# A change to a kernel

A Trainium2 kernel in raw Bass. Each change is traced through the code before it is run; then its result is given, and at the end why.

## The inputs

The reference program's inputs, by name, type and shape:

~~~text
x: float32 [3327, 128]
adj: float32 [3327, 3327]
L0_gnn_W: float32 [128, 128]
L0_gnn_a: float32 [64, 1]
L0_gnn_gamma: float32 [128]
L0_gnn_beta: float32 [128]
L0_ffn_Wq_pk: float32 [128, 1024]
L0_ffn_pk_keys: float32 [2, 128, 8, 64]
L0_ffn_Wq: float32 [128, 1024]
L0_ffn_keys_table: float32 [131072, 128]
L0_ffn_values_table: float32 [131072, 128]
L0_ffn_Wo: float32 [1024, 128]
~~~

## The kernel

This version passes the check below. Parts that the changes do not touch are left out, as marked.

~~~python
from contextlib import ExitStack
import concourse.bass as bass
from concourse import mybir
P = 128
ALU = mybir.AluOpType
ACT = mybir.ActivationFunctionType
AX_X = mybir.AxisListType.X
F32 = mybir.dt.float32
U32 = mybir.dt.uint32
LN_EPS = 1e-05
ALPHA = 0.2
NEG_INF = -9000000000000000.0
CAUSAL_NEG = -3.0e38
REMOVED = -3.4e38
TOPK = 16
RECTS = [(0, 1, 16), (1, 1, 8), (2, 2, 5), (4, 4, 3), (8, 8, 1)]
NCAND = sum(r * c for _, r, c in RECTS)
def build(nc, x, adj, gnn_w, a_src, a_dst, gamma, beta, wqpk_t, pk_t, wq, kv_table, wo, out):
    N = adj.shape[1]
    T = x.shape[1]
    NP = T * P
    GH = a_src.shape[1]
    HD = P // GH
    NH = wo.shape[1]
    NUM_KV = kv_table.shape[0] // NH
    NK = pk_t.shape[2]
    DK = pk_t.shape[0]
    CH = (T + 3) // 4
    SCALE = float(P) ** -0.5
    PAIRS = T // 2
    assert T % 2 == 0 and (T - 1) * P < N <= NP
    def width(b):
        return min(P, N - b * P)
    def chunk(c):
        return min(512, NP - c * 512)
    ACT_CHUNKS = [0, 1, 2, 3, 4, 5]
    DVE_CHUNKS = [c for c in range(CH) if c not in ACT_CHUNKS]
    chunks = [t // 4 + 1 for t in range(T)]
    chunk0 = [sum(chunks[:t]) for t in range(T)]
    CPH = sum(chunks)
    assert CPH % 2 == 0
    with ExitStack() as ctx:
        def sb(name, shape, dt=F32):
            return ctx.enter_context(nc.sbuf_tensor(name, shape, dt))
        def sem(name):
            return ctx.enter_context(nc.semaphore(name))
        ps = ctx.enter_context(nc.psum_tensor("ps", [P, 8, 512], F32))
        ident = sb("ident", [P, P])
        causal = sb("causal", [P, P])
# ... lines 50 to 60 left out
        wq_head = sb("wq_head", [P, P])
        xres = sb("xres", [P, T, P])
        xT = sb("xT", [P, NP])
        kT = sb("kT", [P, NP])
        v_sb = sb("v_sb", [P, T, P])
        big = sb("big", [P, 2 * NP + GH * NP + 4 * 512])
# ... lines 67 to 78 left out
        cand = sb("cand", [P, 2, NCAND])
        cand_rest = sb("cand_rest", [P, NCAND])
        fin_val = sb("fin_val", [P, TOPK])
        fin_pos = sb("fin_pos", [P, TOPK], U32)
        fin_neg = sb("fin_neg", [P, 1])
        hit = sb("hit", [P, TOPK, NCAND])
        row_f = sb("row_f", [P, TOPK])
        row_no = sb("row_no", [P, 2, TOPK], U32)
        wexp = sb("wexp", [P, TOPK])
        wsum = sb("wsum", [P, 1])
        wrec = sb("wrec", [P, 1])
        wts = sb("wts", [P, 2, TOPK])
        smax = sb("smax", [P, CH + 1])
        nmax = sb("nmax", [P, 1])
        rpart = sb("rpart", [P, CH])
        rtot = sb("rtot", [P, 1])
        rrec = sb("rrec", [P, 1])
# ... lines 96 to 100 left out
        rows_sb = big[:, 0:2 * TOPK * 256].rearrange("p (b k n) -> p b k n", b=2, k=TOPK)
        o1 = 2 * TOPK * 256
        diag = big[:, o1:o1 + TOPK * P].rearrange("p (k n) -> p k n", k=TOPK)
        o2 = o1 + TOPK * P
        pt_sb = big[:, o2:o2 + 1024].rearrange("p (b n) -> p b n", b=2)
        o3 = o2 + 1024
        k_tok = big[:, o3:o3 + P]
        qT = big[:, o3 + P:o3 + 2 * P]
        oT = big[:, o3 + 2 * P:o3 + 3 * P]
        prob = z_sb[:, 0, :]
        s_flat = s_sb[:, :, :].rearrange("p t h -> p (t h)")
        v_flat = v_sb[:, :, :].rearrange("p t n -> p (t n)")
        xres_flat = xres[:, :, :].rearrange("p t n -> p (t n)")
        wq_flat = wq_sb[:, :, :].rearrange("p h n -> p (h n)")
        wo_flat = wo_sb[:, :, :].rearrange("p h n -> p (h n)")
# ... lines 116 to 147 left out
        fin_ready = sem("fin_ready")
        wexp_ready = sem("wexp_ready")
        rows_no_ready = sem("rows_no_ready")
        rows_in = [sem("rows_in0"), sem("rows_in1")]
        pool_tick = sem("pool_tick")
        dve_tick = sem("dve_tick")
        diag_ready = sem("diag_ready")
        kv_ps = sem("kv_ps")
        kv_staged = sem("kv_staged")
        kT_ps = sem("kT_ps")
        kT_ready = sem("kT_ready")
        q_ps = sem("q_ps")
        q_ready = sem("q_ready")
        s_ps = sem("s_ps")
        s_read = sem("s_read")
        nmax_ready = sem("nmax_ready")
        exp_done = sem("exp_done")
        pt_ps = sem("pt_ps")
        pt_ready = sem("pt_ready")
        o_ps = sem("o_ps")
        o_ready = sem("o_ready")
        y_ps = sem("y_ps")
        y_added = sem("y_added")
        out_done = sem("out_done")
        block = ctx.enter_context(nc.Block())
        B_SC, B_KV, B_S, B_T, B_O, B_M = 0, 1, 2, 4, 6, 7
        F_XT, F_H, F_HT = 0, CH, 2 * CH
        F_WC = 3 * CH
        F_S = F_WC + (2 * NH + 3) // 4
        F_D = F_S + 1
        F_END = F_D + GH * CH
# ... lines 179 to 195 left out
        def need_emptied(eng, f):
            if f >= 1:
                eng.wait_ge(emptied[0], (f + 1) // 2)
            if f >= 2:
                eng.wait_ge(emptied[1], f // 2)
        @block.sync
        def _(sp):
            sp.dma_start(xres[:], x).then_inc(x_in, 16)
            for dst, src in ((w_sb[:], gnn_w), (asrc_sb[:], a_src), (adst_sb[:], a_dst), (gamma_sb[:], gamma),
                             (beta_sb[:], beta), (wqpk_sb, wqpk_t), (pk_sb, pk_t), (wq_sb[:], wq), (wo_sb[:], wo)):
                sp.dma_start(dst, src).then_inc(weights_in, 16)
            need_emptied(sp, F_S)
            for b in range(2):
                sp.dma_start(adj_sb[:, b, 0:N], adj[b * P:(b + 1) * P, :]).then_inc(adj_in[b], 16)
            with sp.Fori(1, PAIRS) as i:
                for b in range(2):
                    sp.wait_ge(adj_used, 2 * i + b - 1)
                    sp.dma_start(adj_sb[:, b, 0:N], adj[bass.ds(i * (2 * P) + b * P, P), :]).then_inc(adj_in[b], 16)
            sp.wait_ge(y_added, T * NH)
            sp.dma_start(out.rearrange("(t p) c -> p t c", p=P), xres[:]).then_inc(out_done, 16)
            sp.wait_ge(out_done, 16)
        @block.gpsimd
        def _(pool):
            nc.gpsimd.memset(ident[:], 0.0).then_inc(pool_own, 1)
            nc.gpsimd.memset(causal[:], 0.0).then_inc(pool_own, 1)
            pool.wait_ge(pool_own, 2)
            nc.gpsimd.affine_select(out=ident[:], in_=ident[:], compare_op=ALU.not_equal, fill=1.0, base=0,
                                    pattern=[[-1, P]], channel_multiplier=1).then_inc(consts, 1)
            nc.gpsimd.affine_select(out=causal[:], in_=causal[:], compare_op=ALU.is_ge, fill=CAUSAL_NEG, base=0,
                                    pattern=[[-1, P]], channel_multiplier=1).then_inc(consts, 1)
            nc.gpsimd.iota(cand_no[:], pattern=[[1, NCAND]], base=0, channel_multiplier=0,
                           allow_small_or_imprecise_dtypes=True).then_inc(consts, 1)
            nc.gpsimd.iota(head_base[:], pattern=[[NUM_KV // 2, NH]], base=0, channel_multiplier=0,
                           allow_small_or_imprecise_dtypes=True).then_inc(consts, 1)
            def gather(i, t):
                b = t % 2
                pool.wait_ge(rows_no_ready, i * T + t + 1)
                pool.sem_inc(pool_tick, 1)
                if not (t < 2 and isinstance(i, int) and i == 0):
                    pool.wait_ge(kv_ps, i * T + t - 1)
                    pool.sem_inc(pool_tick, 1)
                for k in range(TOPK):
                    nc.gpsimd.indirect_dma_start(rows_sb[:, b, k, :], None, kv_table[:, :],
                                                 bass.IndirectOffsetOnAxis(ap=row_no[:, b, k:k + 1], axis=0)
                                                 ).then_inc(rows_in[b], 16)
            for t in range(2):
                gather(0, t)
            def head(i, last):
                for t in range(2, T):
                    gather(i, t)
                if not last:
                    for t in range(2):
                        gather(i + 1, t)
            head(0, False)
            with pool.Fori(1, NH - 1) as i:
                head(i, False)
            head(NH - 1, True)
        @block.tensor
        def _(pe):
            def room(f):
                if f >= 8:
                    pe.wait_ge(emptied[f % 2], (f - 8) // 2 + 1)
# ... lines 258 to 303 left out
                def turn(c):
                    for j in range(chunk(c) // P):
                        m = 4 * c + j
                        w = width(m)
                        mm = pe.transpose(ps[0:w, c % 4, j * P:(j + 1) * P], z_sb[:, b, m * P:m * P + w], ident[:])
                    mm.then_inc(gt_ps, 1)
# ... lines 310 to 342 left out
            pe.wait_ge(x3T_act, CH)
            def scores(i, t):
                if not (t == 0 and isinstance(i, int) and i == 0):
                    pe.wait_ge(scores_read, i * T + t)
                pe.matmul(ps[:, B_SC, 0:2 * NK], xT[:, t * P:(t + 1) * P],
                          wc_pairs[:, bass.ds(i * 2 * NK, 2 * NK)], start=True, stop=True).then_inc(scores_ready, 1)
            def attend(i, t, ahead):
                u = i * T + t
                if t == 0:
                    pe.wait_ge(wq_ready, i + 1)
                pe.matmul(ps[:, B_O, 0:P], wq_head[:], xT[:, t * P:(t + 1) * P], start=True, stop=True).then_inc(q_ps, 1)
                pe.wait_ge(diag_ready, u + 1)
                pe.wait_ge(rows_in[t % 2], (i * (T // 2) + t // 2 + 1) * (16 * TOPK))
                if not (t == 0 and isinstance(i, int) and i == 0):
                    pe.wait_ge(kv_staged, 2 * u)
                for k in range(TOPK):
                    mm = pe.matmul(ps[:, B_KV, 0:256], diag[:, k, :], rows_sb[:, t % 2, k, :],
                                   start=(k == 0), stop=(k == TOPK - 1))
                mm.then_inc(kv_ps, 1)
                if ahead is not None:
                    scores(*ahead)
                pe.wait_ge(kv_staged, 2 * u + 2)
                if not (t == 0 and isinstance(i, int) and i == 0):
                    pe.wait_ge(y_added, u)
                pe.transpose(ps[:, B_M, P:2 * P], k_tok, ident[:]).then_inc(kT_ps, 1)
                pe.wait_ge(q_ready, u + 1)
                pe.wait_ge(kT_ready, u + 1)
                for c in range(chunks[t]):
                    g = chunk0[t] + c
                    if not (g < 2 and isinstance(i, int) and i == 0):
                        pe.wait_ge(s_read, i * CPH + g - 1)
                    w = min(512, (t + 1) * P - c * 512)
                    pe.matmul(ps[:, B_S + g % 2, 0:w], qT, kT[:, c * 512:c * 512 + w], start=True, stop=True).then_inc(s_ps, 1)
                def turn(c):
                    pe.wait_ge(exp_done, i * CPH + chunk0[t] + c + 1)
                    w = min(4, t + 1 - 4 * c)
                    for j in range(w):
                        mm = pe.transpose(ps[:, B_T + (chunk0[t] + c) % 2, j * P:(j + 1) * P],
                                          prob[:, (4 * c + j) * P:(4 * c + j + 1) * P], ident[:])
                    mm.then_inc(pt_ps, 1)
                turn(0)
                for c in range(chunks[t]):
                    if c + 1 < chunks[t]:
                        turn(c + 1)
                    pe.wait_ge(pt_ready, i * CPH + chunk0[t] + c + 1)
                    for j in range(min(4, t + 1 - 4 * c)):
                        m = 4 * c + j
                        mm = pe.matmul(ps[:, B_O, 0:P], v_sb[:, m, :], pt_sb[:, (chunk0[t] + c) % 2, j * P:(j + 1) * P],
                                       start=(m == 0), stop=(m == t))
                mm.then_inc(o_ps, 1)
                pe.wait_ge(o_ready, u + 1)
                pe.matmul(ps[:, B_M, 2 * P:3 * P], oT, wo_flat[:, bass.ds(i * P, P)], start=True, stop=True).then_inc(y_ps, 1)
            for t in range(3):
                scores(0, t)
            def head(i, last):
                for t in range(T):
                    attend(i, t, (i, t + 3) if t + 3 < T else None if last else (i + 1, t + 3 - T))
            head(0, False)
            with pe.Fori(1, NH - 1) as i:
                head(i, False)
            head(NH - 1, True)
        @block.scalar
        def _(act):
            act.wait_ge(var_ready, 1)
            nc.scalar.activation(stat[:, 2, :], stat[:, 1, :], ACT.Sqrt, bias=eps[:], scale=1.0 / P).then_inc(std_ready, 1)
            for f in range(0, F_END, 2):
                dst, w = prologue_fill(f)
                act.wait_ge(filled, f + 1)
                nc.scalar.copy(dst, ps[:, f % 8, 0:w]).then_inc(emptied[0], 1)
            def softmax(it, u):
                n = it * 8 + u
                b = u % 2
                act.wait_ge(z_ready, n + 1)
                act.wait_ge(negc_ready, n + 1)
                nc.scalar.activation(z_sb[:, b, 0:N], z_sb[:, b, 0:N], ACT.Exp, bias=negc[:, b:b + 1],
                                     accum_out=rsum[:, b:b + 1]).then_inc(p_ready, 1)
            def copies(it, u):
                n = it * 8 + u
                for j, c in enumerate(ACT_CHUNKS):
                    act.wait_ge(gt_ps, n * CH + c + 1)
                    nc.scalar.copy(gpt4[:, c % 4, 0:chunk(c)], ps[:, c % 4, 0:chunk(c)]).then_inc(gt_act, 1)
            need_emptied(act, F_END)
            softmax(0, 0)
            for u in range(1, 8):
                softmax(0, u)
                copies(0, u - 1)
            with act.Fori(1, PAIRS) as it:
                for u in range(8):
                    softmax(it, u)
                    if u == 0:
                        copies(it - 1, 7)
                    else:
                        copies(it, u - 1)
            copies(PAIRS - 1, 7)
            for k in range(2):
                act.wait_ge(var_ready, 2 + k)
                nc.scalar.activation(stat[:, 2, :], stat[:, 1, :], ACT.Sqrt, bias=eps[:], scale=1.0 / P).then_inc(std_ready, 1)
            for c in range(CH):
                act.wait_ge(x3_ps, c + 1)
                nc.scalar.copy(xT[:, c * 512:c * 512 + chunk(c)], ps[:, c % 2, 0:chunk(c)]).then_inc(x3T_act, 1)
            def weights(i, t):
                act.wait_ge(fin_ready, i * T + t + 1)
                nc.scalar.activation(wexp[:], fin_val[:], ACT.Exp, bias=fin_neg[:], accum_out=wsum[:]).then_inc(wexp_ready, 1)
            def attend(i, t, ahead):
                u = i * T + t
                if t == 0:
                    if not (isinstance(i, int) and i == 0):
                        act.wait_ge(q_ps, u)
                        act.sem_inc(act_tick, 1)
                    nc.scalar.copy(wq_head[:], wq_flat[:, bass.ds(i * P, P)]).then_inc(wq_ready, 1)
                act.wait_ge(q_ps, u + 1)
                nc.scalar.copy(qT, ps[:, B_O, 0:P]).then_inc(q_ready, 1)
                if ahead is not None:
                    weights(*ahead)
                act.wait_ge(kv_ps, u + 1)
                nc.scalar.copy(k_tok, ps[:, B_KV, 0:P]).then_inc(kv_staged, 1)
                nc.scalar.copy(v_sb[:, t, :], ps[:, B_KV, P:2 * P]).then_inc(kv_staged, 1)
                act.wait_ge(nmax_ready, u + 1)
                for c in range(chunks[t] + 1):
                    if c < chunks[t]:
                        w = min(512, (t + 1) * P - c * 512)
                        nc.scalar.activation(prob[:, c * 512:c * 512 + w], prob[:, c * 512:c * 512 + w], ACT.Exp,
                                             bias=nmax[:], accum_out=rpart[:, c:c + 1]).then_inc(exp_done, 1)
                    if c >= 1:
                        g = chunk0[t] + c - 1
                        w = min(512, (t + 1) * P - (c - 1) * 512)
                        act.wait_ge(pt_ps, i * CPH + g + 1)
                        nc.scalar.copy(pt_sb[:, g % 2, 0:w], ps[:, B_T + g % 2, 0:w]).then_inc(pt_ready, 1)
                act.wait_ge(o_ps, u + 1)
                nc.scalar.copy(oT, ps[:, B_O, 0:P]).then_inc(o_ready, 1)
            weights(0, 0)
            weights(0, 1)
            def head(i, last):
                for t in range(T):
                    attend(i, t, (i, t + 2) if t + 2 < T else None if last else (i + 1, t + 2 - T))
            head(0, False)
            with act.Fori(1, NH - 1) as i:
                head(i, False)
            head(NH - 1, True)
        @block.vector
        def _(dve):
            own = [0]
            def mark(ins):
                own[0] += 1
                ins.then_inc(dve_own, 1)
                return own[0]
            def after(n):
                dve.wait_ge(dve_own, n)
            def restart():
                after(own[0])
                dve.sem_clear(dve_own)
                own[0] = 0
            def bc(ap):
                return ap.unsqueeze(2).to_broadcast([P, T, P])
# ... lines 497 to 516 left out
            def mask_row(it, u):
                tt = u // GH
                dve.wait_ge(adj_in[tt], it * 16 + 16)
                return mark(nc.vector.tensor_scalar(adj_sb[:, tt, 0:N], adj_sb[:, tt, 0:N], 0.0, NEG_INF,
                                                    ALU.is_le, ALU.mult))
# ... lines 522 to 580 left out
            def top16(dst, idx, src, spare, first_done=None):
                a = mark(nc.vector.max(dst[:, 0:8], src))
                after(a)
                b = mark(nc.vector.max_index(idx[:, 0:8], dst[:, 0:8], src))
                c = mark(nc.vector.match_replace(spare, dst[:, 0:8], src, REMOVED))
                after(c)
                d = mark(nc.vector.max(dst[:, 8:16], spare))
                after(d)
                return mark(nc.vector.max_index(idx[:, 8:16], dst[:, 8:16], spare))
            def choose(i, t):
                u = i * T + t
                dve.wait_ge(scores_ready, u + 1)
                dve.sem_inc(dve_tick, 1)
                for half in range(2):
                    top16(top_val[:, half, 0, :], top_idx[:, half, :], ps[:, B_SC, half * NK:(half + 1) * NK], rest[:, half, :])
                after(own[0])
                dve.sem_inc(scores_read, 1)
                a = mark(nc.vector.tensor_scalar(top_val[:, 0, 1, :], top_idx[:, 0, :], hb_flat[:, bass.ds(i, 1)], None, ALU.add))
                b = mark(nc.vector.tensor_scalar(top_val[:, 1, 1, :], top_idx[:, 1, :], float(NK), None, ALU.mult))
                after(b)
                at = 0
                for i0, r, c in RECTS:
                    a0 = top_val[:, 0, :, i0:i0 + r].unsqueeze(3).to_broadcast([P, 2, r, c])
                    a1 = top_val[:, 1, :, 0:c].unsqueeze(2).to_broadcast([P, 2, r, c])
                    o = cand[:, :, at:at + r * c].rearrange("p k (r c) -> p k r c", r=r)
                    if r == 1:
                        a0 = top_val[:, 0, :, i0:i0 + 1].to_broadcast([P, 2, c])
                        a1 = top_val[:, 1, :, 0:c]
                        o = cand[:, :, at:at + c]
                    elif c == 1:
                        a0 = top_val[:, 0, :, i0:i0 + r]
                        a1 = top_val[:, 1, :, 0:1].to_broadcast([P, 2, r])
                        o = cand[:, :, at:at + r]
                    d = mark(nc.vector.tensor_tensor(o, a0, a1, ALU.add))
                    at += r * c
                after(d)
                if not (isinstance(i, int) and i == 0 and t == 0):
                    dve.wait_ge(wexp_ready, u)
                    dve.sem_inc(dve_tick, 1)
                top16(fin_val, fin_pos, cand[:, 0, :], cand_rest[:])
                after(own[0])
                nc.vector.tensor_scalar(fin_neg[:], fin_val[:, 0:1], -1.0, None, ALU.mult).then_inc(fin_ready, 1)
                after(mark(nc.vector.tensor_tensor(hit[:], fin_pos[:].unsqueeze(2).to_broadcast([P, TOPK, NCAND]),
                                                   cand_no[:].unsqueeze(1).to_broadcast([P, TOPK, NCAND]), ALU.is_equal)))
                after(mark(nc.vector.tensor_tensor(hit[:], hit[:], cand[:, 1, :].unsqueeze(1).to_broadcast([P, TOPK, NCAND]),
                                                   ALU.mult)))
                after(mark(nc.vector.tensor_reduce(row_f[:], hit[:], AX_X, ALU.add)))
                if not (isinstance(i, int) and i == 0 and t < 2):
                    dve.wait_ge(rows_in[t % 2], (i * (T // 2) + t // 2) * (16 * TOPK))
                nc.vector.tensor_copy(row_no[:, t % 2, :], row_f[:]).then_inc(rows_no_ready, 1)
                dve.wait_ge(wexp_ready, u + 1)
                after(mark(nc.vector.reciprocal(wrec[:], wsum[:])))
                after(mark(nc.vector.tensor_scalar(wts[:, t % 2, :], wexp[:], wrec[:, 0:1], None, ALU.mult)))
                restart()
            def spread(i, t):
                u = i * T + t
                if not (isinstance(i, int) and i == 0 and t == 0):
                    dve.wait_ge(kv_ps, u)
                nc.vector.tensor_tensor(diag, ident[:].unsqueeze(1).to_broadcast([P, TOPK, P]),
                                        wts[:, t % 2, :].unsqueeze(2).to_broadcast([P, TOPK, P]), ALU.mult).then_inc(diag_ready, 1)
            def attend(i, t, ahead, nxt):
                u = i * T + t
                if ahead is not None:
                    choose(*ahead)
                dve.wait_ge(kT_ps, u + 1)
                nc.vector.tensor_copy(kT[:, t * P:(t + 1) * P], ps[:, B_M, P:2 * P]).then_inc(kT_ready, 1)
                for c in range(chunks[t]):
                    g = chunk0[t] + c
                    w = min(512, (t + 1) * P - c * 512)
                    last = c == chunks[t] - 1
                    dve.wait_ge(s_ps, i * CPH + g + 1)
                    if last and w > P:
                        w -= P
                        mark(nc.vector.tensor_scalar(prob[:, c * 512:c * 512 + w], ps[:, B_S + g % 2, 0:w], SCALE, None,
                                                     ALU.mult, ALU.max, accum_out=smax[:, c:c + 1]))
                    elif not last:
                        nc.vector.tensor_scalar(prob[:, c * 512:c * 512 + w], ps[:, B_S + g % 2, 0:w], SCALE, None,
                                                ALU.mult, ALU.max, accum_out=smax[:, c:c + 1]).then_inc(s_read, 1)
                    else:
                        w = 0
                    if last:
                        k = c + (w > 0)
                        dve.sem_inc(dve_tick, 1)
                        nc.vector.tensor_tensor_reduce(
                            out=prob[:, t * P:(t + 1) * P], in0=ps[:, B_S + g % 2, w:w + P], in1=causal[:], scale=SCALE,
                            scalar=-3.4e38, op0=ALU.add, op1=ALU.max, accum_out=smax[:, k:k + 1]).then_inc(s_read, 1)
                dve.wait_ge(s_read, i * CPH + chunk0[t] + chunks[t])
                after(own[0]) if own[0] else None
                mark(nc.vector.tensor_reduce(rtot[:], smax[:, 0:k + 1], AX_X, ALU.max))
                after(own[0])
                nc.vector.tensor_scalar(nmax[:], rtot[:], -1.0, None, ALU.mult).then_inc(nmax_ready, 1)
                if nxt is not None:
                    spread(*nxt)
                dve.wait_ge(exp_done, i * CPH + chunk0[t] + chunks[t])
                after(mark(nc.vector.tensor_reduce(rtot[:], rpart[:, 0:chunks[t]], AX_X, ALU.add)))
                after(mark(nc.vector.reciprocal(rrec[:], rtot[:])))
                dve.wait_ge(y_ps, u + 1)
                row = xres_flat[:, t * P:(t + 1) * P]
                nc.vector.scalar_tensor_tensor(out=row, in0=ps[:, B_M, 2 * P:3 * P], scalar=rrec[:, 0:1], in1=row,
                                               op0=ALU.mult, op1=ALU.add).then_inc(y_added, 1)
                dve.wait_ge(y_added, u + 1)
                dve.sem_inc(dve_tick, 1)
                restart()
            choose(0, 0)
            choose(0, 1)
            spread(0, 0)
            def head(i, last):
                for t in range(T):
                    attend(i, t, (i, t + 2) if t + 2 < T else None if last else (i + 1, t + 2 - T),
                           (i, t + 1) if t + 1 < T else None if last else (i + 1, 0))
            head(0, False)
            with dve.Fori(1, NH - 1) as i:
                head(i, False)
            head(NH - 1, True)
def kernel(x, adj, L0_gnn_W, L0_gnn_a, L0_gnn_gamma, L0_gnn_beta, L0_ffn_Wq_pk, L0_ffn_pk_keys, L0_ffn_Wq,
           L0_ffn_keys_table, L0_ffn_values_table, L0_ffn_Wo):
    import numpy as np
    import concourse.bacc as bacc
    from concourse.bass_utils import run_bass_kernel_spmd
    n, d = np.shape(x)
    tiles = -(-n // P)
    xp = np.zeros((tiles * P, d), np.asarray(x).dtype)
    xp[:n] = x
    xp = np.ascontiguousarray(xp.reshape(tiles, P, d).transpose(1, 0, 2))
    adjp = np.zeros((tiles * P, n), np.asarray(adj).dtype)
    adjp[:n] = adj
    a = np.asarray(L0_gnn_a)[:, 0]
    hd = a.shape[0] // 2
    gh = d // hd
    a_src = np.zeros((d, gh), a.dtype)
    a_dst = np.zeros((d, gh, P), a.dtype)
    for h in range(gh):
        a_src[h * hd:(h + 1) * hd, h] = a[:hd]
        a_dst[h * hd:(h + 1) * hd, h, :] = a[hd:, None]
    gamma = np.ascontiguousarray(np.broadcast_to(np.asarray(L0_gnn_gamma)[None, :], (P, d)))
    beta = np.ascontiguousarray(np.broadcast_to(np.asarray(L0_gnn_beta)[None, :], (P, d)))
    pk = np.asarray(L0_ffn_pk_keys)
    halves, nk, nh, dk = pk.shape
    pk_t = np.ascontiguousarray(pk.transpose(3, 2, 0, 1)).reshape(dk, nh * halves, nk)
    wqpk = np.asarray(L0_ffn_Wq_pk).reshape(d, halves, nh, dk)
    wqpk_t = np.ascontiguousarray(wqpk.transpose(3, 2, 1, 0)).reshape(dk, nh * halves, d)
    wq = np.asarray(L0_ffn_Wq).reshape(d, nh, d)
    kv = np.concatenate([np.asarray(L0_ffn_keys_table), np.asarray(L0_ffn_values_table)], axis=1)
    wo = np.ascontiguousarray(np.asarray(L0_ffn_Wo).reshape(nh, d, d).transpose(1, 0, 2))
    nc = bacc.Bacc("TRN2", target_bir_lowering=False, num_devices=1)
    arrays = {"x_rows": xp, "adj_rows": adjp, "gnn_w": np.asarray(L0_gnn_W), "a_src": a_src, "a_dst": a_dst,
              "gamma": gamma, "beta": beta, "wqpk_t": wqpk_t, "pk_t": pk_t, "wq": wq, "kv_table": kv, "wo": wo}
    args = [nc.dram_tensor(name, v.shape, mybir.dt.from_np(v.dtype), kind="ExternalInput").ap()
            for name, v in arrays.items()]
    out = nc.dram_tensor("out_rows", (tiles * P, d), F32, kind="ExternalOutput").ap()
    build(nc, *args, out)
    r = run_bass_kernel_spmd(nc, [arrays], core_ids=[0])
    return r.results[0]["out_rows"][:n]
~~~

## The check

Each version is built for the chip and then run in the instruction-level simulator with its race detector on. The run must end, and the outputs must be finite and agree with the reference within bounds. A version can fail by a data race, a semaphore race, a deadlock, NaN or inf, wrong values, a read of memory that it has not written, or a refusal by the build. The simulator fills memory that was never written with NaN and refuses most reads of bytes that still belong to an earlier tile.

## Change 1, to the kernel above

~~~diff
--- before.py
+++ after.py
@@ -35,6 +35,16 @@
         return min(512, NP - c * 512)
     ACT_CHUNKS = [0, 1, 2, 3, 4, 5]
     DVE_CHUNKS = [c for c in range(CH) if c not in ACT_CHUNKS]
+    RR, RC = 3, 13
+    AHEAD = 4
+    def uses(r, b, t):
+        return (t - b + r - 1) // r if t > b else 0
+    def user_before(r, i, t):
+        if t >= r:
+            return i * T + t - r
+        if isinstance(i, int) and i == 0:
+            return None
+        return (i - 1) * T + max(p for p in range(T) if p % r == t % r)
     chunks = [t // 4 + 1 for t in range(T)]
     chunk0 = [sum(chunks[:t]) for t in range(T)]
     CPH = sum(chunks)
@@ -78,16 +88,16 @@
         rest = sb("rest", [P, 2, NK])
         cand = sb("cand", [P, 2, NCAND])
         cand_rest = sb("cand_rest", [P, NCAND])
-        fin_val = sb("fin_val", [P, TOPK])
+        fin_val = sb("fin_val", [P, RC, TOPK])
         fin_pos = sb("fin_pos", [P, TOPK], U32)
-        fin_neg = sb("fin_neg", [P, 1])
+        fin_neg = sb("fin_neg", [P, RC])
         hit = sb("hit", [P, TOPK, NCAND])
         row_f = sb("row_f", [P, TOPK])
-        row_no = sb("row_no", [P, 2, TOPK], U32)
-        wexp = sb("wexp", [P, TOPK])
-        wsum = sb("wsum", [P, 1])
+        row_no = sb("row_no", [P, RC, TOPK], U32)
+        wexp = sb("wexp", [P, RC, TOPK])
+        wsum = sb("wsum", [P, RC])
         wrec = sb("wrec", [P, 1])
-        wts = sb("wts", [P, 2, TOPK])
+        wts = sb("wts", [P, TOPK])
         smax = sb("smax", [P, CH + 1])
         nmax = sb("nmax", [P, 1])
         rpart = sb("rpart", [P, CH])
@@ -98,10 +108,10 @@
         gpt4 = big[:, (2 + GH) * NP:(2 + GH) * NP + 4 * 512].rearrange("p (b n) -> p b n", b=4)
         wqpk_sb = big[0:DK, 0:2 * NH * P].rearrange("p (h n) -> p h n", h=2 * NH)
         pk_sb = big[0:DK, NP:NP + 2 * NH * NK].rearrange("p (h n) -> p h n", h=2 * NH)
-        rows_sb = big[:, 0:2 * TOPK * 256].rearrange("p (b k n) -> p b k n", b=2, k=TOPK)
-        o1 = 2 * TOPK * 256
-        diag = big[:, o1:o1 + TOPK * P].rearrange("p (k n) -> p k n", k=TOPK)
-        o2 = o1 + TOPK * P
+        rows_sb = big[:, 0:RR * TOPK * 256].rearrange("p (b k n) -> p b k n", b=RR, k=TOPK)
+        o1 = RR * TOPK * 256
+        diag = big[:, o1:o1 + 2 * TOPK * P].rearrange("p (b k n) -> p b k n", b=2, k=TOPK)
+        o2 = o1 + 2 * TOPK * P
         pt_sb = big[:, o2:o2 + 1024].rearrange("p (b n) -> p b n", b=2)
         o3 = o2 + 1024
         k_tok = big[:, o3:o3 + P]
@@ -148,16 +158,14 @@
         fin_ready = sem("fin_ready")
         wexp_ready = sem("wexp_ready")
         rows_no_ready = sem("rows_no_ready")
-        rows_in = [sem("rows_in0"), sem("rows_in1")]
+        rows_in = [sem(f"rows_in{b}") for b in range(RR)]
         pool_tick = sem("pool_tick")
         dve_tick = sem("dve_tick")
         diag_ready = sem("diag_ready")
         kv_ps = sem("kv_ps")
         kv_staged = sem("kv_staged")
-        kT_ps = sem("kT_ps")
-        kT_ready = sem("kT_ready")
-        q_ps = sem("q_ps")
-        q_ready = sem("q_ready")
+        qk_ps = sem("qk_ps")
+        qk_ready = sem("qk_ready")
         s_ps = sem("s_ps")
         s_read = sem("s_read")
         nmax_ready = sem("nmax_ready")
@@ -228,28 +236,22 @@
             nc.gpsimd.iota(head_base[:], pattern=[[NUM_KV // 2, NH]], base=0, channel_multiplier=0,
                            allow_small_or_imprecise_dtypes=True).then_inc(consts, 1)
             def gather(i, t):
-                b = t % 2
+                b = t % RR
                 pool.wait_ge(rows_no_ready, i * T + t + 1)
                 pool.sem_inc(pool_tick, 1)
-                if not (t < 2 and isinstance(i, int) and i == 0):
-                    pool.wait_ge(kv_ps, i * T + t - 1)
+                before = user_before(RR, i, t)
+                if before is not None:
+                    pool.wait_ge(kv_ps, before + 1)
                     pool.sem_inc(pool_tick, 1)
                 for k in range(TOPK):
                     nc.gpsimd.indirect_dma_start(rows_sb[:, b, k, :], None, kv_table[:, :],
-                                                 bass.IndirectOffsetOnAxis(ap=row_no[:, b, k:k + 1], axis=0)
+                                                 bass.IndirectOffsetOnAxis(ap=row_no[:, t % RC, k:k + 1], axis=0)
                                                  ).then_inc(rows_in[b], 16)
-            for t in range(2):
+            for t in range(T):
                 gather(0, t)
-            def head(i, last):
-                for t in range(2, T):
+            with pool.Fori(1, NH) as i:
+                for t in range(T):
                     gather(i, t)
-                if not last:
-                    for t in range(2):
-                        gather(i + 1, t)
-            head(0, False)
-            with pool.Fori(1, NH - 1) as i:
-                head(i, False)
-            head(NH - 1, True)
         @block.tensor
         def _(pe):
             def room(f):
@@ -346,33 +348,46 @@
                     pe.wait_ge(scores_read, i * T + t)
                 pe.matmul(ps[:, B_SC, 0:2 * NK], xT[:, t * P:(t + 1) * P],
                           wc_pairs[:, bass.ds(i * 2 * NK, 2 * NK)], start=True, stop=True).then_inc(scores_ready, 1)
-            def attend(i, t, ahead):
+            def sum_rows(i, t):
+                u = i * T + t
+                pe.wait_ge(diag_ready, u + 1)
+                pe.wait_ge(rows_in[t % RR], (i * uses(RR, t % RR, T) + t // RR + 1) * (16 * TOPK))
+                if not (isinstance(i, int) and i == 0 and t == 0):
+                    pe.wait_ge(kv_staged, 2 * u)
+                for k in range(TOPK):
+                    mm = pe.matmul(ps[:, B_KV, 0:256], diag[:, t % 2, k, :], rows_sb[:, t % RR, k, :],
+                                   start=(k == 0), stop=(k == TOPK - 1))
+                mm.then_inc(kv_ps, 1)
+            def queries_keys(i, t):
                 u = i * T + t
                 if t == 0:
                     pe.wait_ge(wq_ready, i + 1)
-                pe.matmul(ps[:, B_O, 0:P], wq_head[:], xT[:, t * P:(t + 1) * P], start=True, stop=True).then_inc(q_ps, 1)
-                pe.wait_ge(diag_ready, u + 1)
-                pe.wait_ge(rows_in[t % 2], (i * (T // 2) + t // 2 + 1) * (16 * TOPK))
-                if not (t == 0 and isinstance(i, int) and i == 0):
-                    pe.wait_ge(kv_staged, 2 * u)
-                for k in range(TOPK):
-                    mm = pe.matmul(ps[:, B_KV, 0:256], diag[:, k, :], rows_sb[:, t % 2, k, :],
-                                   start=(k == 0), stop=(k == TOPK - 1))
-                mm.then_inc(kv_ps, 1)
-                if ahead is not None:
-                    scores(*ahead)
-                pe.wait_ge(kv_staged, 2 * u + 2)
-                if not (t == 0 and isinstance(i, int) and i == 0):
-                    pe.wait_ge(y_added, u)
-                pe.transpose(ps[:, B_M, P:2 * P], k_tok, ident[:]).then_inc(kT_ps, 1)
-                pe.wait_ge(q_ready, u + 1)
-                pe.wait_ge(kT_ready, u + 1)
+                if not (isinstance(i, int) and i == 0 and t < 2):
+                    pe.wait_ge(y_added, u - 1)
+                elif t == 1:
+                    pe.wait_ge(qk_ready, 2)
+                pe.matmul(ps[:, B_M, 0:P], wq_head[:], xT[:, t * P:(t + 1) * P], start=True, stop=True)
+                pe.wait_ge(kv_staged, 2 * u + 1)
+                pe.transpose(ps[:, B_M, P:2 * P], k_tok, ident[:]).then_inc(qk_ps, 1)
+            def out_part(i, t):
+                pe.wait_ge(o_ready, i * T + t + 1)
+                pe.matmul(ps[:, B_M, 2 * P:3 * P], oT, wo_flat[:, bass.ds(i * P, P)], start=True, stop=True).then_inc(y_ps, 1)
+            def attend(i, t, before, nxt, ahead):
+                u = i * T + t
+                pe.wait_ge(qk_ready, 2 * u + 2)
                 for c in range(chunks[t]):
                     g = chunk0[t] + c
                     if not (g < 2 and isinstance(i, int) and i == 0):
                         pe.wait_ge(s_read, i * CPH + g - 1)
                     w = min(512, (t + 1) * P - c * 512)
                     pe.matmul(ps[:, B_S + g % 2, 0:w], qT, kT[:, c * 512:c * 512 + w], start=True, stop=True).then_inc(s_ps, 1)
+                    if c == 0 and before is not None:
+                        out_part(*before)
+                if ahead is not None:
+                    scores(*ahead)
+                if nxt is not None:
+                    sum_rows(*nxt)
+                    queries_keys(*nxt)
                 def turn(c):
                     pe.wait_ge(exp_done, i * CPH + chunk0[t] + c + 1)
                     w = min(4, t + 1 - 4 * c)
@@ -381,6 +396,7 @@
                                           prob[:, (4 * c + j) * P:(4 * c + j + 1) * P], ident[:])
                     mm.then_inc(pt_ps, 1)
                 turn(0)
+                pe.wait_ge(kv_staged, 2 * u + 2)
                 for c in range(chunks[t]):
                     if c + 1 < chunks[t]:
                         turn(c + 1)
@@ -390,17 +406,24 @@
                         mm = pe.matmul(ps[:, B_O, 0:P], v_sb[:, m, :], pt_sb[:, (chunk0[t] + c) % 2, j * P:(j + 1) * P],
                                        start=(m == 0), stop=(m == t))
                 mm.then_inc(o_ps, 1)
-                pe.wait_ge(o_ready, u + 1)
-                pe.matmul(ps[:, B_M, 2 * P:3 * P], oT, wo_flat[:, bass.ds(i * P, P)], start=True, stop=True).then_inc(y_ps, 1)
-            for t in range(3):
+            def step(i, t, d):
+                if t + d < T:
+                    return (i, t + d)
+                return None if isinstance(i, int) and i == NH - 1 else (i + 1, t + d - T)
+            for t in range(AHEAD):
                 scores(0, t)
-            def head(i, last):
+            sum_rows(0, 0)
+            queries_keys(0, 0)
+            def head(i):
                 for t in range(T):
-                    attend(i, t, (i, t + 3) if t + 3 < T else None if last else (i + 1, t + 3 - T))
-            head(0, False)
+                    before = (i, t - 1) if t else None if isinstance(i, int) and i == 0 else (i - 1, T - 1)
+                    attend(i, t, before, step(i, t, 1), step(i, t, AHEAD))
+            head(0)
             with pe.Fori(1, NH - 1) as i:
-                head(i, False)
-            head(NH - 1, True)
+                head(i)
+            head(NH - 1)
+            pe.wait_ge(y_added, T * NH - 1)
+            out_part(NH - 1, T - 1)
         @block.scalar
         def _(act):
             act.wait_ge(var_ready, 1)
@@ -422,18 +445,13 @@
                     act.wait_ge(gt_ps, n * CH + c + 1)
                     nc.scalar.copy(gpt4[:, c % 4, 0:chunk(c)], ps[:, c % 4, 0:chunk(c)]).then_inc(gt_act, 1)
             need_emptied(act, F_END)
-            softmax(0, 0)
-            for u in range(1, 8):
+            for u in range(8):
                 softmax(0, u)
-                copies(0, u - 1)
+                copies(0, u)
             with act.Fori(1, PAIRS) as it:
                 for u in range(8):
                     softmax(it, u)
-                    if u == 0:
-                        copies(it - 1, 7)
-                    else:
-                        copies(it, u - 1)
-            copies(PAIRS - 1, 7)
+                    copies(it, u)
             for k in range(2):
                 act.wait_ge(var_ready, 2 + k)
                 nc.scalar.activation(stat[:, 2, :], stat[:, 1, :], ACT.Sqrt, bias=eps[:], scale=1.0 / P).then_inc(std_ready, 1)
@@ -441,44 +459,60 @@
                 act.wait_ge(x3_ps, c + 1)
                 nc.scalar.copy(xT[:, c * 512:c * 512 + chunk(c)], ps[:, c % 2, 0:chunk(c)]).then_inc(x3T_act, 1)
             def weights(i, t):
+                b = t % RC
                 act.wait_ge(fin_ready, i * T + t + 1)
-                nc.scalar.activation(wexp[:], fin_val[:], ACT.Exp, bias=fin_neg[:], accum_out=wsum[:]).then_inc(wexp_ready, 1)
-            def attend(i, t, ahead):
+                nc.scalar.activation(wexp[:, b, :], fin_val[:, b, :], ACT.Exp, bias=fin_neg[:, b:b + 1],
+                                     accum_out=wsum[:, b:b + 1]).then_inc(wexp_ready, 1)
+            def values(i, t):
+                nc.scalar.copy(v_sb[:, t, :], ps[:, B_KV, P:2 * P]).then_inc(kv_staged, 1)
+            def keys_values(i, t):
                 u = i * T + t
                 if t == 0:
                     if not (isinstance(i, int) and i == 0):
-                        act.wait_ge(q_ps, u)
+                        act.wait_ge(qk_ps, u)
                         act.sem_inc(act_tick, 1)
                     nc.scalar.copy(wq_head[:], wq_flat[:, bass.ds(i * P, P)]).then_inc(wq_ready, 1)
-                act.wait_ge(q_ps, u + 1)
-                nc.scalar.copy(qT, ps[:, B_O, 0:P]).then_inc(q_ready, 1)
+                act.wait_ge(kv_ps, u + 1)
+                nc.scalar.copy(k_tok, ps[:, B_KV, 0:P]).then_inc(kv_staged, 1)
+                if t > 0 or (isinstance(i, int) and i == 0):
+                    values(i, t)
+                act.wait_ge(qk_ps, u + 1)
+                nc.scalar.copy(qT, ps[:, B_M, 0:P]).then_inc(qk_ready, 1)
+                nc.scalar.copy(kT[:, t * P:(t + 1) * P], ps[:, B_M, P:2 * P]).then_inc(qk_ready, 1)
+            def attend(i, t, nxt, ahead):
+                u = i * T + t
+                act.wait_ge(nmax_ready, u + 1)
+                for c in range(chunks[t]):
+                    w = min(512, (t + 1) * P - c * 512)
+                    nc.scalar.activation(prob[:, c * 512:c * 512 + w], prob[:, c * 512:c * 512 + w], ACT.Exp,
+                                         bias=nmax[:], accum_out=rpart[:, c:c + 1]).then_inc(exp_done, 1)
+                if nxt is not None:
+                    keys_values(*nxt)
+                for c in range(chunks[t]):
+                    g = chunk0[t] + c
+                    w = min(512, (t + 1) * P - c * 512)
+                    act.wait_ge(pt_ps, i * CPH + g + 1)
+                    nc.scalar.copy(pt_sb[:, g % 2, 0:w], ps[:, B_T + g % 2, 0:w]).then_inc(pt_ready, 1)
+                act.wait_ge(o_ps, u + 1)
+                nc.scalar.copy(oT, ps[:, B_O, 0:P]).then_inc(o_ready, 1)
+                if t == T - 1 and nxt is not None:
+                    values(*nxt)
                 if ahead is not None:
                     weights(*ahead)
-                act.wait_ge(kv_ps, u + 1)
-                nc.scalar.copy(k_tok, ps[:, B_KV, 0:P]).then_inc(kv_staged, 1)
-                nc.scalar.copy(v_sb[:, t, :], ps[:, B_KV, P:2 * P]).then_inc(kv_staged, 1)
-                act.wait_ge(nmax_ready, u + 1)
-                for c in range(chunks[t] + 1):
-                    if c < chunks[t]:
-                        w = min(512, (t + 1) * P - c * 512)
-                        nc.scalar.activation(prob[:, c * 512:c * 512 + w], prob[:, c * 512:c * 512 + w], ACT.Exp,
-                                             bias=nmax[:], accum_out=rpart[:, c:c + 1]).then_inc(exp_done, 1)
-                    if c >= 1:
-                        g = chunk0[t] + c - 1
-                        w = min(512, (t + 1) * P - (c - 1) * 512)
-                        act.wait_ge(pt_ps, i * CPH + g + 1)
-                        nc.scalar.copy(pt_sb[:, g % 2, 0:w], ps[:, B_T + g % 2, 0:w]).then_inc(pt_ready, 1)
-                act.wait_ge(o_ps, u + 1)
-                nc.scalar.copy(oT, ps[:, B_O, 0:P]).then_inc(o_ready, 1)
-            weights(0, 0)
-            weights(0, 1)
-            def head(i, last):
+            def step(i, t, d):
+                if t + d < T:
+                    return (i, t + d)
+                return None if isinstance(i, int) and i == NH - 1 else (i + 1, t + d - T)
+            for t in range(AHEAD):
+                weights(0, t)
+            keys_values(0, 0)
+            def head(i):
                 for t in range(T):
-                    attend(i, t, (i, t + 2) if t + 2 < T else None if last else (i + 1, t + 2 - T))
-            head(0, False)
+                    attend(i, t, step(i, t, 1), step(i, t, AHEAD))
+            head(0)
             with act.Fori(1, NH - 1) as i:
-                head(i, False)
-            head(NH - 1, True)
+                head(i)
+            head(NH - 1)
         @block.vector
         def _(dve):
             own = [0]
@@ -614,84 +648,94 @@
                     d = mark(nc.vector.tensor_tensor(o, a0, a1, ALU.add))
                     at += r * c
                 after(d)
-                if not (isinstance(i, int) and i == 0 and t == 0):
-                    dve.wait_ge(wexp_ready, u)
+                b = t % RC
+                before = user_before(RC, i, t)
+                if before is not None:
+                    dve.wait_ge(wexp_ready, before + 1)
                     dve.sem_inc(dve_tick, 1)
-                top16(fin_val, fin_pos, cand[:, 0, :], cand_rest[:])
+                top16(fin_val[:, b, :], fin_pos, cand[:, 0, :], cand_rest[:])
                 after(own[0])
-                nc.vector.tensor_scalar(fin_neg[:], fin_val[:, 0:1], -1.0, None, ALU.mult).then_inc(fin_ready, 1)
+                nc.vector.tensor_scalar(fin_neg[:, b:b + 1], fin_val[:, b, 0:1], -1.0, None, ALU.mult).then_inc(fin_ready, 1)
                 after(mark(nc.vector.tensor_tensor(hit[:], fin_pos[:].unsqueeze(2).to_broadcast([P, TOPK, NCAND]),
                                                    cand_no[:].unsqueeze(1).to_broadcast([P, TOPK, NCAND]), ALU.is_equal)))
                 after(mark(nc.vector.tensor_tensor(hit[:], hit[:], cand[:, 1, :].unsqueeze(1).to_broadcast([P, TOPK, NCAND]),
                                                    ALU.mult)))
                 after(mark(nc.vector.tensor_reduce(row_f[:], hit[:], AX_X, ALU.add)))
-                if not (isinstance(i, int) and i == 0 and t < 2):
-                    dve.wait_ge(rows_in[t % 2], (i * (T // 2) + t // 2) * (16 * TOPK))
-                nc.vector.tensor_copy(row_no[:, t % 2, :], row_f[:]).then_inc(rows_no_ready, 1)
-                dve.wait_ge(wexp_ready, u + 1)
-                after(mark(nc.vector.reciprocal(wrec[:], wsum[:])))
-                after(mark(nc.vector.tensor_scalar(wts[:, t % 2, :], wexp[:], wrec[:, 0:1], None, ALU.mult)))
+                if before is not None:
+                    bt = t - RC if t >= RC else max(p for p in range(T) if p % RC == t % RC)
+                    bi = i if t >= RC else i - 1
+                    dve.wait_ge(rows_in[bt % RR], (bi * uses(RR, bt % RR, T) + bt // RR + 1) * (16 * TOPK))
+                nc.vector.tensor_copy(row_no[:, b, :], row_f[:]).then_inc(rows_no_ready, 1)
                 restart()
             def spread(i, t):
                 u = i * T + t
-                if not (isinstance(i, int) and i == 0 and t == 0):
-                    dve.wait_ge(kv_ps, u)
-                nc.vector.tensor_tensor(diag, ident[:].unsqueeze(1).to_broadcast([P, TOPK, P]),
-                                        wts[:, t % 2, :].unsqueeze(2).to_broadcast([P, TOPK, P]), ALU.mult).then_inc(diag_ready, 1)
-            def attend(i, t, ahead, nxt):
-                u = i * T + t
-                if ahead is not None:
-                    choose(*ahead)
-                dve.wait_ge(kT_ps, u + 1)
-                nc.vector.tensor_copy(kT[:, t * P:(t + 1) * P], ps[:, B_M, P:2 * P]).then_inc(kT_ready, 1)
+                b = t % RC
+                dve.wait_ge(wexp_ready, u + 1)
+                after(mark(nc.vector.reciprocal(wrec[:], wsum[:, b:b + 1])))
+                after(mark(nc.vector.tensor_scalar(wts[:], wexp[:, b, :], wrec[:, 0:1], None, ALU.mult)))
+                if not (isinstance(i, int) and i == 0 and t < 2):
+                    dve.wait_ge(kv_ps, u - 1)
+                nc.vector.tensor_tensor(diag[:, t % 2, :, :], ident[:].unsqueeze(1).to_broadcast([P, TOPK, P]),
+                                        wts[:].unsqueeze(2).to_broadcast([P, TOPK, P]), ALU.mult).then_inc(diag_ready, 1)
+            def add_part(i, t):
+                u = i * T + t
+                dve.wait_ge(y_ps, u + 1)
+                row = xres_flat[:, t * P:(t + 1) * P]
+                nc.vector.scalar_tensor_tensor(out=row, in0=ps[:, B_M, 2 * P:3 * P], scalar=rrec[:, 0:1], in1=row,
+                                               op0=ALU.mult, op1=ALU.add).then_inc(y_added, 1)
+            def attend(i, t, before, diag_for, ahead):
+                u = i * T + t
                 for c in range(chunks[t]):
                     g = chunk0[t] + c
                     w = min(512, (t + 1) * P - c * 512)
                     last = c == chunks[t] - 1
                     dve.wait_ge(s_ps, i * CPH + g + 1)
-                    if last and w > P:
-                        w -= P
+                    if not last:
+                        nc.vector.tensor_scalar(prob[:, c * 512:c * 512 + w], ps[:, B_S + g % 2, 0:w], SCALE, None,
+                                                ALU.mult, ALU.max, accum_out=smax[:, c:c + 1]).then_inc(s_read, 1)
+                        continue
+                    w -= P
+                    if w:
                         mark(nc.vector.tensor_scalar(prob[:, c * 512:c * 512 + w], ps[:, B_S + g % 2, 0:w], SCALE, None,
                                                      ALU.mult, ALU.max, accum_out=smax[:, c:c + 1]))
-                    elif not last:
-                        nc.vector.tensor_scalar(prob[:, c * 512:c * 512 + w], ps[:, B_S + g % 2, 0:w], SCALE, None,
-                                                ALU.mult, ALU.max, accum_out=smax[:, c:c + 1]).then_inc(s_read, 1)
-                    else:
-                        w = 0
-                    if last:
-                        k = c + (w > 0)
-                        dve.sem_inc(dve_tick, 1)
-                        nc.vector.tensor_tensor_reduce(
-                            out=prob[:, t * P:(t + 1) * P], in0=ps[:, B_S + g % 2, w:w + P], in1=causal[:], scale=SCALE,
-                            scalar=-3.4e38, op0=ALU.add, op1=ALU.max, accum_out=smax[:, k:k + 1]).then_inc(s_read, 1)
+                    k = c + (w > 0)
+                    dve.sem_inc(dve_tick, 1)
+                    nc.vector.tensor_tensor_reduce(
+                        out=prob[:, t * P:(t + 1) * P], in0=ps[:, B_S + g % 2, w:w + P], in1=causal[:], scale=SCALE,
+                        scalar=-3.4e38, op0=ALU.add, op1=ALU.max, accum_out=smax[:, k:k + 1]).then_inc(s_read, 1)
                 dve.wait_ge(s_read, i * CPH + chunk0[t] + chunks[t])
-                after(own[0]) if own[0] else None
-                mark(nc.vector.tensor_reduce(rtot[:], smax[:, 0:k + 1], AX_X, ALU.max))
-                after(own[0])
+                after(mark(nc.vector.tensor_reduce(rtot[:], smax[:, 0:k + 1], AX_X, ALU.max)))
                 nc.vector.tensor_scalar(nmax[:], rtot[:], -1.0, None, ALU.mult).then_inc(nmax_ready, 1)
-                if nxt is not None:
-                    spread(*nxt)
+                if before is not None:
+                    add_part(*before)
+                if diag_for is not None:
+                    spread(*diag_for)
+                if ahead is not None:
+                    choose(*ahead)
+                if before is not None:
+                    dve.wait_ge(y_added, u)
                 dve.wait_ge(exp_done, i * CPH + chunk0[t] + chunks[t])
                 after(mark(nc.vector.tensor_reduce(rtot[:], rpart[:, 0:chunks[t]], AX_X, ALU.add)))
                 after(mark(nc.vector.reciprocal(rrec[:], rtot[:])))
-                dve.wait_ge(y_ps, u + 1)
-                row = xres_flat[:, t * P:(t + 1) * P]
-                nc.vector.scalar_tensor_tensor(out=row, in0=ps[:, B_M, 2 * P:3 * P], scalar=rrec[:, 0:1], in1=row,
-                                               op0=ALU.mult, op1=ALU.add).then_inc(y_added, 1)
-                dve.wait_ge(y_added, u + 1)
-                dve.sem_inc(dve_tick, 1)
                 restart()
-            choose(0, 0)
-            choose(0, 1)
+            def step(i, t, d):
+                if t + d < T:
+                    return (i, t + d)
+                return None if isinstance(i, int) and i == NH - 1 else (i + 1, t + d - T)
+            for t in range(AHEAD):
+                choose(0, t)
             spread(0, 0)
-            def head(i, last):
+            spread(0, 1)
+            restart()
+            def head(i):
                 for t in range(T):
-                    attend(i, t, (i, t + 2) if t + 2 < T else None if last else (i + 1, t + 2 - T),
-                           (i, t + 1) if t + 1 < T else None if last else (i + 1, 0))
-            head(0, False)
+                    before = (i, t - 1) if t else None if isinstance(i, int) and i == 0 else (i - 1, T - 1)
+                    attend(i, t, before, step(i, t, 2), step(i, t, AHEAD))
+            head(0)
             with dve.Fori(1, NH - 1) as i:
-                head(i, False)
-            head(NH - 1, True)
+                head(i)
+            head(NH - 1)
+            add_part(NH - 1, T - 1)
 def kernel(x, adj, L0_gnn_W, L0_gnn_a, L0_gnn_gamma, L0_gnn_beta, L0_ffn_Wq_pk, L0_ffn_pk_keys, L0_ffn_Wq,
            L0_ffn_keys_table, L0_ffn_values_table, L0_ffn_Wo):
     import numpy as np
~~~

### Trace

1. Hunks in order.
 - Helpers `RR, RC = 3, 13`, `AHEAD = 4`, `uses`, `user_before`.
 - `fin_val`, `fin_neg`, `row_no`, `wexp`, `wsum` gain 13 slots; `wts` drops to one.
 - In `big`, rows get 3 buffers and diag 2; pt, k_tok, qT and oT move up.
 - Three `rows_in`; `qk_ps`/`qk_ready` replace four semaphores.
 - Pool gathers on 3 slots.
 - PE splits into `sum_rows`, `queries_keys`, `out_part`; q moves from bank 6 to bank 7.
 - ACT: `copies(it, u)` follows `softmax(it, u)`; kT is copied by ACT; `values` is split off.
 - DVE: choose runs 4 ahead, spread 2 ahead, and `add_part` is one tile late; one `after(own[0])` goes.

2. Sizes. `ACT_CHUNKS` 0..5 and the `8` units over two row tiles suggest T = 22, CH = 6, GH = 4, NP = 2816. Then `big` holds 6*2816+2048 = 18944 floats. Rows take 12288, diag ends at 16384, pt at 17408, oT at 17792. It fits. The slot buffers add about 2.3 KiB; the full total cannot be formed because declarations are left out.

3. Does the moved pt/qT/oT meet live `gpt4` (16896 up)? ACT writes pt only after `pt_ps`, long after PE's GNN matmuls, and matmuls complete in program order per the Trainium skill's TensorE page. The first gather waits `rows_no_ready`, which follows `scores_ready`, which follows `x3T_act`. Nothing printed keeps GNN data in `big` past that.

4. `rows_in` counts. `uses(3,b,22)` gives 8, 7, 7, matching tiles 0..21, 1..19 and 2..20. Head 1 tile 0 waits (8+0+1)*256 = 2304 on slot 0, the ninth use. `user_before(3,1,0)` is tile 21 of head 0, so Pool waits `kv_ps` 22. Tile 21's sum runs in PE attend 20, so no cycle arises. Two gathers never share a semaphore in flight: `kv_ps` of the earlier user follows PE's full wait on it. The skill's DMA page warns about exactly that sharing, and the order here closes it.

5. RC slots. Choose (1,0) reuses slot 0 of tile 13, nine tiles earlier; (1,9) reuses tile 9. It waits `wexp_ready` before overwriting `fin_val` and the full `rows_in` before overwriting `row_no`. `wexp[b]` is overwritten by ACT after `fin_ready` of the new choose, which DVE issues after the old spread read that slot. The orders hold.

6. `diag` parity: T is even, so t%2 is u%2. Spread u waits `kv_ps` u-1, so sums 0..u-2 are complete and the buffer is free. `wts` is one buffer: spread(0,1) writes it after spread(0,0)'s multiply, a write after a read, closed by the awaited `after(mark(...))` on the reciprocal in between. The RAW is closed by `after(mark(...))`.

7. Bank 7 has three users. `queries_keys` u waits `y_added` u-1, so DVE's reads of parts 0..u-2 are over. For (0,1), `add_part` has not begun, and `qk_ready` 2 covers ACT's reads. `out_part` u-1 follows `pe.wait_ge(qk_ready, 2 * u + 2)`, so ACT has left the bank. DVE reads part u-1 after `y_ps`; PE next writes the bank in `queries_keys` u+1 after `y_added` u. The last `out_part` waits `y_added` T*NH-1. No engine pair overlaps.

8. Banks 1 and 6. `sum_rows` u waits `kv_staged` 2u, both copies of u-1. PV into bank 6 for u follows `out_part` u-1, which waited `o_ready` u; q no longer uses this bank.

9. Head boundary. K of (i,0) raises `kv_staged` to 2u+1, enough for the transpose. `values(i,0)` is delayed past `o_ps` of the last tile, the last reader of `v_sb[:,0]`. PE waits 2u+2 before PV of (i,0), and `sum_rows(i,1)` needs the same count; ACT raises it at the end of the preceding attend. kT's first block is overwritten after `qk_ps`, issued after the last score matmuls. qT closes the same way. `k_tok` is rewritten after ACT saw the previous `qk_ps`.

10. Is there a wait cycle in attend u? PE scores need `qk_ready`; `out_part` u-1 needs `o_ready` from ACT attend u-1. Scores u+4 need choose u+3, done in DVE attend u-1. `sum_rows` u+1 needs spread u+1, also in DVE attend u-1, and weights u+1 from ACT attend u-3. `queries_keys` u+1 needs `add_part` u-1, placed after `nmax_ready` and before choose u+4. ACT exponentials precede `keys_values`. All edges point backward. Prologue: four chooses, four weights, then two spreads; Pool's fourth gather waits `kv_ps` 1, which does not hold DVE.

11. prob, nmax, rpart, rrec. DVE writes prob u+1 after `s_ps`, issued after PE's transposes of u. nmax and rtot are rewritten after `exp_done`. rrec is rewritten after `dve.wait_ge(y_added, u)`. pt and B_T keep the order in which turn c+2 follows PV c.

12. Removed `after(own[0])` before the reduce over `smax`. For t = 1, w = 128: tensor_scalar writes `smax[:,0]` with only `dve_own`, tensor_tensor_reduce writes `smax[:,1]` with `s_read`, and the reduce waits `s_read` alone. Is slot 0 ordered? The intervening instruction is on the same strict FIFO queue, and its completion is awaited. The skill's VectorE page finds that one intervening DVE op removes the stale read, so the data is there. Whether the detector carries that order from the later increment is the open point. The following `after(mark(...))` covers both marks before `nmax_ready`, so ACT's reads of prob are ordered.

13. `dve_own` counts. Choose calls `restart()` mid-attend; its marks are all awaited and `own` returns to 0. The end of attend has two awaited marks, then the clear. Every loop trip starts at 0.

14. ACT's `copies(it, u)` now precedes the next softmax. Copies need `gt_ps` of unit n. The unit sequencing on PE and DVE (gnn_unit, collect, times_h) is left out, so a hidden dependence on the next softmax cannot be settled. Counts on `gt_ps` and `gt_act` are unchanged.

15. New operands: ACT reads PSUM bank 7 into SBUF, which is legal; `add_part` has one PSUM input. Symbolic indices such as `(i-1)*P` are the same kind as the earlier `(i+1)` ones. `y_added` totals T*NH for the final store.

16. Weighing. No fault is established. The riskiest access is the `smax` reduce, closed by `dve.wait_ge(s_read, i * CPH + chunk0[t] + chunks[t])` with in-order DVE execution. Bank 7 sharing is closed by `pe.wait_ge(y_added, u - 1)` and `qk_ready`. The expectation is a pass, with a data race on `smax` as the main alternative.

Verdict before the run: it passes the check (chance of passing: 75 in 100).

### Result

The version passed the check.

## Why change 1 passed

A near version deadlocked:

~~~text
DeadlockException: Deadlock detected!
simulate(): machine quiescent with 52 timeline(s) still parked — deadlock:
  core 0 I-11201: parked on SemWait { wait: SyncWait { sync_type: semaphore, id: 150, ant_name: Some("o_ps"), wait_mode: sem_ge_imm, wait_value: Some(26), wait_reg: None }, receive_overhead_ns: 8 }
  core 0 I-15532: parked on SemWait { wait: SyncWait { sync_type: semaphore, id: 144, ant_name: Some("s_ps"), wait_mode: sem_ge_reg, wait_value: None, wait_reg: Some("DVE_tmp_15529") }, receive_overhead_ns: 11 }
[cut]
~~~

From that version to this one:

~~~diff
--- before.py
+++ after.py
@@ -36,5 +36,5 @@
     ACT_CHUNKS = [0, 1, 2, 3, 4, 5]
     DVE_CHUNKS = [c for c in range(CH) if c not in ACT_CHUNKS]
-    RR, RC = 3, 4
+    RR, RC = 3, 13
     AHEAD = 4
     def uses(r, b, t):
@@ -368,5 +368,5 @@
                     pe.wait_ge(qk_ready, 2)
                 pe.matmul(ps[:, B_M, 0:P], wq_head[:], xT[:, t * P:(t + 1) * P], start=True, stop=True)
-                pe.wait_ge(kv_staged, 2 * u + 2)
+                pe.wait_ge(kv_staged, 2 * u + 1)
                 pe.transpose(ps[:, B_M, P:2 * P], k_tok, ident[:]).then_inc(qk_ps, 1)
             def out_part(i, t):
@@ -397,4 +397,5 @@
                     mm.then_inc(pt_ps, 1)
                 turn(0)
+                pe.wait_ge(kv_staged, 2 * u + 2)
                 for c in range(chunks[t]):
                     if c + 1 < chunks[t]:
@@ -422,4 +423,5 @@
                 head(i)
             head(NH - 1)
+            pe.wait_ge(y_added, T * NH - 1)
             out_part(NH - 1, T - 1)
         @block.scalar
@@ -462,4 +464,6 @@
                 nc.scalar.activation(wexp[:, b, :], fin_val[:, b, :], ACT.Exp, bias=fin_neg[:, b:b + 1],
                                      accum_out=wsum[:, b:b + 1]).then_inc(wexp_ready, 1)
+            def values(i, t):
+                nc.scalar.copy(v_sb[:, t, :], ps[:, B_KV, P:2 * P]).then_inc(kv_staged, 1)
             def keys_values(i, t):
                 u = i * T + t
@@ -471,7 +475,6 @@
                 act.wait_ge(kv_ps, u + 1)
                 nc.scalar.copy(k_tok, ps[:, B_KV, 0:P]).then_inc(kv_staged, 1)
-                if t == 0 and not (isinstance(i, int) and i == 0):
-                    act.wait_ge(o_ps, u)
-                nc.scalar.copy(v_sb[:, t, :], ps[:, B_KV, P:2 * P]).then_inc(kv_staged, 1)
+                if t > 0 or (isinstance(i, int) and i == 0):
+                    values(i, t)
                 act.wait_ge(qk_ps, u + 1)
                 nc.scalar.copy(qT, ps[:, B_M, 0:P]).then_inc(qk_ready, 1)
@@ -493,4 +496,6 @@
                 act.wait_ge(o_ps, u + 1)
                 nc.scalar.copy(oT, ps[:, B_O, 0:P]).then_inc(o_ready, 1)
+                if t == T - 1 and nxt is not None:
+                    values(*nxt)
                 if ahead is not None:
                     weights(*ahead)
~~~

The easiest place to break is the head boundary. Inside `attend(i, T-1, ...)` ACT calls `keys_values` for the next head's tile 0 before it makes the last tile's `pt_sb` copies. `v_sb[:, 0, :]` may be overwritten only after PE's last PV matmul has read it, and that matmul waits `pt_ready`, which ACT raises later on the same queue.

The near version put `act.wait_ge(o_ps, u)` inside `keys_values`. Its message shows a wait on `o_ps` with value 26: the immediate `u` of tile (1, 0), so T = 26. In the printed code only ACT waits on `o_ps`. It holds `kv_staged` at 53, while PE's `queries_keys(1, 0)` wants 2*26+2 = 54 before `turn(0)`. `o_ps` 26 never comes. The parked `s_ps` wait is DVE's, likely downstream.

Here `keys_values` skips the V copy at such a boundary, and `values(*nxt)` follows `act.wait_ge(o_ps, u + 1)` and the `oT` copy. PE needs only `2 * u + 1` before the key transpose and asks for `2 * u + 2` only in that tile's own `attend`: first in `sum_rows` for the next tile, then again after `turn(0)`. Both halves are needed: a late V copy with the old PE wait would still close a cycle (not run). The deciding rule comes from the code: an in-order queue must not wait for a result that needs its own later instruction.

On a chip. No chip run of this version is shown, and a pass in the simulator leaves that open.

The trace in hindsight. The forecast was right. Step 9 decided it: V delayed past `o_ps`, `2u+1` enough for the transpose.

False, from a guessed shape:
- Step 2, "T = 22, CH = 6" and "NP = 2816": 26, 7 and 3328; `big` holds 22016 floats, not 18944.
- Step 3, "`gpt4` (16896 up)": it starts at 19968, beyond oT's end at 17792.
- Step 4, "8, 7 and 7" and "2304": 9, 9, 8 and 2560, the tenth use; "tiles 0..21, 1..19 and 2..20" are 0..24, 1..25 and 2..23; "tile 21", "`kv_ps` 22", "attend 20" are tile 24, 25 and attend 23.
- Step 5, "nine tiles earlier" and "(1,9) reuses tile 9": thirteen, and tile 22.

Steps 12 and 14 left the detector's view of `smax` and the left-out GNN lines open; the pass settles both for the simulator only.

To carry over. When a copy is prefetched across a loop boundary on an in-order engine, check that its wait does not need an instruction queued later on that engine, and that the consumer's semaphore count asks only for what is staged by then.
